# A change to a kernel

A Trainium2 kernel in raw Bass. Each change is traced through the code before it is run; then its result is given, and at the end why.

## The inputs

The reference program's inputs, by name, type and shape:

~~~text
L0_attn_x: float32 [16, 256, 128]
L0_attn_phazor_init_re: float32 [128]
L0_attn_phazor_init_im: float32 [128]
L0_attn_phazor_angle: float32 [128]
L0_attn_ln_minus_ln_phazor_abs: float32 [128]
L0_attn_last_conv_re: float32 [128]
L0_attn_last_conv_im: float32 [128]
L0_attn_ln_phazor_scale: float32 [128]
L0_ffn_router: float32 [128, 8]
L0_ffn_experts_gate: float32 [8, 128, 64]
L0_ffn_experts_up: float32 [8, 128, 64]
L0_ffn_experts_down: float32 [8, 64, 128]
L0_ffn_shared_gate: float32 [128, 128]
L0_ffn_shared_up: float32 [128, 128]
L0_ffn_shared_down: float32 [128, 128]
L1_attn_gamma: float32 [128]
L1_attn_w_q: float32 [128, 1024]
L1_attn_w_kv: float32 [128, 2048]
L1_attn_null_kv: float32 [16, 4, 64]
L1_attn_q_scale: float32 [64]
L1_attn_k_scale: float32 [64]
L1_attn_w_out: float32 [1024, 128]
L1_ffn_router_w: float32 [128, 4]
L1_ffn_router_b: float32 [4]
L1_ffn_load_balancer: float32 [4]
L1_ffn_sw_w1: float32 [128, 512]
L1_ffn_sw_w3: float32 [128, 512]
L1_ffn_sw_w2: float32 [512, 128]
L1_ffn_me_eq_w: float32 [128, 128]
L1_ffn_me_eq_b: float32 [128]
L1_ffn_me_wv: float32 [128, 128]
L1_ffn_me_bv: float32 [128]
L1_ffn_me_wo: float32 [128, 128]
L1_ffn_me_bo: float32 [128]
L1_ffn_me_c1w: float32 [128, 256]
L1_ffn_me_c1b: float32 [256]
L1_ffn_me_c2w: float32 [256, 128]
L1_ffn_me_c2b: float32 [128]
L1_ffn_ce_syn_w: float32 [128, 128]
L1_ffn_ce_syn_b: float32 [128]
L1_ffn_ce_wv: float32 [128, 128]
L1_ffn_ce_bv: float32 [128]
L1_ffn_ce_wo: float32 [128, 128]
L1_ffn_ce_bo: float32 [128]
L1_ffn_ce_n1g: float32 [128]
L1_ffn_ce_n1b: float32 [128]
L1_ffn_ce_f1w: float32 [128, 256]
L1_ffn_ce_f1b: float32 [256]
L1_ffn_ce_f2w: float32 [256, 128]
L1_ffn_ce_f2b: float32 [128]
L1_ffn_ce_n2g: float32 [128]
L1_ffn_ce_n2b: float32 [128]
L1_ffn_ce_gen_w: float32 [128, 128]
L1_ffn_ce_gen_b: float32 [128]
L1_ffn_ml_w1: float32 [128, 512]
L1_ffn_ml_b1: float32 [512]
L1_ffn_ml_w2: float32 [512, 128]
L1_ffn_ml_b2: float32 [128]
~~~

## The kernel

This version passes the check below. Parts that the changes do not touch are left out, as marked.

~~~python
from contextlib import ExitStack
import numpy as np
from concourse import mybir
F32 = mybir.dt.float32
F32R = mybir.dt.float32r
I32 = mybir.dt.int32
U32 = mybir.dt.uint32
ALU = mybir.AluOpType
ACT = mybir.ActivationFunctionType
AX_X = mybir.AxisListType.X
P = 128
EPS = 1e-5
# ... lines 13 to 87 left out
f_end_stats a_scores.6 a_scores.7 l_dstats.0 l_dstats.1 l_astats.0 a_o.0 l_astats.1 a_o.1
# ... lines 89 to 92 left out
a_m.0 a_m.1 a_k.0 a_null f_turn.0 f_turn.1 a_k.1 f_ce.0 f_ce.1 f_sw.0 a_t.0 a_kr.0 a_m.2 f_sw.1 f_me.0 a_k.2 f_ceT
f_sw.2 f_relu.0 f_relu.1 a_k.3 f_sw.3 f_ce2 a_t.1 a_kr.1 a_m.3 a_kt a_v.0 f_ce2T l_turn2 f_ml.0 f_ml.1 a_t.2 f_me.1
f_ml.2 f_ml.3 a_v.1 a_t.3 f_out.0 a_v.2 f_out.1 l_turn3 f_out.2 a_v.3 l_route a_scores.0 l_g.0 f_out.3 a_nT
a_scores.1 l_g.1 l_u.0 a_mix.0 a_scores.2 l_u.1 l_cT a_mix.1 a_scores.3 l_g.2 l_c.0 a_mix.2 a_scores.4 l_u.2 l_c.1
l_g.3 a_mix.3 a_scores.5 l_u.3 l_c.2 a_mix.4 a_scores.6 l_c.3 l_g.4 l_u.4 a_mix.5 a_scores.7 a_mix.6 l_down.0
l_down.1 l_down.2 l_down.3 a_mix.7 a_out.0 a_out.1 l_x.0 l_x.1
""",
    "DVE": """
f_stats.0 f_stats.1 a_ss.0 f_apply.0 f_apply.1 a_null a_ss.1 f_turn.0 f_turn.1 a_u.0 f_ce f_hid.0 f_ce_apply f_route
f_hid.1 a_ss.2 a_u.1 f_hid.2 a_u.2 f_ce2 f_hid.3 f_ce2_apply a_kss f_pick a_ss.3 l_turn2 a_u.3 l_res a_nexp l_norm
l_turn3 f_out.0 l_route f_out.1 l_pick f_out.2 l_hg.0 f_out.3 a_nT l_hu.0 l_coef a_mix.0 l_hg.1 a_mix.1 l_cT
f_end_stats l_hc.0 l_hu.1 l_hg.2 a_mix.2 l_hc.1 l_hu.2 a_mix.3 l_hg.3 l_hu.3 l_hc.2 a_mix.4 a_mix.5 l_hg.4 l_hu.4
l_hc.3 f_end a_mix.6 l_dstats.0 l_dstats.1 l_end.0 a_mix.7 l_end.1 l_astats.1 l_astats.0 a_o.0 l_aapply.1 l_aapply.0
a_end.0 l_xl.0 a_o.1 l_xl.1 a_end.1
""",
    "ACT": """
a_m.0 a_m.1 a_k.0 f_turn.0 f_turn.1 a_k.1 f_sw.0 a_t.0 a_m.2 f_sw.1 f_me.0 f_ceT f_sw.2 a_k.2 f_relu.0 f_relu.1
a_k.3 f_sw.3 f_pick a_t.1 a_ks a_m.3 a_v.0 f_ce2T f_ml.0 f_ml.1 a_t.2 f_me.1 f_ml.2 f_ml.3 a_v.1 a_t.3 a_nexp a_v.2
l_turn3 a_v.3 a_scores.0 l_g.0 l_exp a_scores.1 l_g.1 a_scores.2 l_cT a_scores.3 l_g.2 a_scores.4 l_g.3 a_scores.5
a_scores.6 l_g.4 a_scores.7 l_x.0 l_x.1
""",
    "POOL": """
f_stats.1 f_stats.0 a_ss.0 f_ce a_ss.1 a_keep f_ce_apply a_ss.2 f_ce2 a_kss.0.0 a_ss.3 l_turn2 a_kss.0.1 l_res
f_bias a_kss.1.0 a_kss.1.1 a_scores.0 a_scores.1 a_scores.2 a_scores.3 a_scores.4 a_scores.5 a_scores.6 f_end_stats
a_scores.7 l_dstats.0 l_dstats.1 l_astats.1 l_astats.0 a_o.0 a_o.1
""",
}
LAST_A = {
# ... lines 121 to 144 stand in the diff
LAST_F = {
    "PE": """
f_warm.1 f_swa f_mea.1 f_mea.0 f_turn.1 f_ce.1 f_me.0 f_sw.0 f_me.1 f_ml.0 f_sw.1 f_ml.1 f_ml.2 f_ceT f_ml.3 f_sw.2
f_relu.0 f_relu.1 f_sw.3 f_ce2 f_out.0 f_out.1 f_ce2T f_out.2 f_gen.0 f_out.3 f_gen.1
""",
    "DVE": """
f_stats.1 f_apply.1 f_turn.1 f_ce f_route f_ce_apply f_hid.0 f_pick f_hid.1 f_hid.2 f_hid.3 f_ce2 f_ce2_apply
f_out.0 f_out.1 f_out.2 f_gen.0 f_zstats.0 f_out.3 f_gen.1 f_zstats.1 f_zend.0 f_zend.1
""",
    "ACT": """
f_turn.1 f_me.0 f_sw.0 f_me.1 f_ml.0 f_ml.1 f_pick f_ceT f_ml.2 f_sw.1 f_sw.2 f_relu.0 f_relu.1 f_sw.3 f_ml.3 f_ce2T
""",
    "POOL": """
f_stats.1 f_ce f_ce_apply f_bias f_ce2 f_zstats.0 f_zstats.1
# ... lines 159 to 162 left out
        self.sem, self.per = sem, per
    def at(self, g, n=None):
        return g * self.per + (self.per if n is None else n)
# ... lines 166 to 173 left out
        self.scale, self.add = (1.0 + EPS, EPS * EPS) if twice else (1.0, EPS)
# ... lines 175 to 182 left out
        self.scale, self.add = (1.0 + EPS, EPS * EPS) if twice else (1.0, EPS)
def program(nc, a, out):
    x = a["L0_attn_x"]
    B, L, D = x.shape
    SEQ = 2
    G = B // SEQ
    T = SEQ * L // P
    N = T * P
    H, DH, NULLS = 16, 64, 2
# ... lines 192 to 195 left out
    J1 = I1 // P
    E1 = a["L1_ffn_router_w"].shape[1]
# ... lines 198 to 203 left out
    U = 8
    QW = 4
    with ExitStack() as ctx:
# ... lines 207 to 212 left out
        bank = [ctx.enter_context(nc.psum_tensor(f"bank{i}", [P, 512], F32)) for i in range(8)]
# ... lines 214 to 244 left out
        w0_down = sb("w0_down", [P, J0 + 1, P])
# ... lines 246 to 250 left out
        ones = sb("ones", [P, 32])
# ... lines 252 to 263 left out
        w_ml2 = sb("w_ml2", [P, J1, P])
        b_me = sb("b_me", [P, 2])
        b_f1 = sb("b_f1", [P, 2])
        b_ml = sb("b_ml", [P, J1])
# ... lines 268 to 271 left out
        xin = sb("xin", [P, T, D])
        xn = sb("xn", [P, T, D])
        x1 = sb("x1", [P, T, D])
# ... lines 275 to 282 left out
        conv = sb("conv", [P, 4, N])
        ce_rows = sb("ce_rows", [P, T, D])
# ... lines 285 to 296 left out
        square = sb("square", [P, 4, 512])
# ... lines 298 to 302 left out
        kT = sb("kT", [P, 8, N])
# ... lines 304 to 307 left out
        den = sb("den", [P, 2 * QW])
# ... lines 309 to 319 left out
        square_flat = square[:].rearrange("p k n -> p (k n)")
# ... lines 321 to 324 left out
        def early(pr, j):
            return pr[:, 2 * j::4 - j, :]
        def late(pr, j):
            return pr[:, 2 * j + 1, :]
        k_square = [unit[:, i // 2, i % 2, :] for i in range(4)]
        k_sums = k_square[0]
        k_sumsq = k_square[1][:, 0:T * H].rearrange("p (t h) -> p t h", h=H)
        mixed_flat = mixed[:].rearrange("p t c -> p (t c)").rearrange("p (j n) -> p j n", n=N)
        hid_sw = [mixed_flat[:, j, :] for j in range(4)]
        hid_me = [mixed_flat[:, 4 + j, :] for j in range(2)]
        hid_relu = [mixed_flat[:, 6 + j, :] for j in range(2)]
        null_rows, null_T = hid_relu[1], hid_sw[3]
        hid_ml = [square[:, j, :] for j in range(4)]
        null_slots = null_p[:, :, :, 0:QW * NULLS].rearrange("p t i (q n) -> p t q i n", n=NULLS)
        den_rows, rec_cols = bank[7][:, 2 * P:4 * P], hid_sw[0][:, 2 * P:4 * P]
        late_probs = []
        for v in (unit_flat[:, 5 * N:5 * N + 2 * PH], square_flat[:, 0:2 * PH]):
            blocks = v.rearrange("p (m i q) -> p m i q", m=2, q=P)
            late_probs.append((blocks[:, :, 4:6, :], blocks[:, :, 1:4:2, :]))
        late_sum = [hid_sw[1 + i].rearrange("p (m j q) -> p m j q", m=2, q=P) for i in range(2)]
        ce_res = x4[:]
        w_f_raw = [v[:].rearrange("p t d -> p (t d)") for v in (x4m, x4, x3)]
        outT = qT
# ... lines 348 to 480 left out
        a_nexp = signal("a_nexp", 1)
        a_sq = signal("a_sq", 2 * T)
        a_ss = signal("a_ss", 2 * T)
# ... lines 484 to 487 left out
        a_kss = signal("a_kss", 1)
# ... lines 489 to 492 left out
        a_exp = signal("a_exp", 2 * H)
        a_mask = signal("a_mask", 2 * H)
        a_late = signal("a_late", U)
        a_nT = signal("a_nT", 1)
# ... lines 497 to 501 left out
        a_pv = signal("a_pv", U)
        a_mix = signal("a_mix", 4 * U)
        a_out = signal("a_out", 2)
# ... lines 505 to 508 left out
        f_pick = signal("f_pick", 10 + 2 * T)
# ... lines 510 to 513 left out
        f_hid = signal("f_hid", 2 * J1)
        f_me = signal("f_me", 2)
        f_meg = signal("f_meg", 2)
        f_ml = signal("f_ml", J1)
        f_mlg = signal("f_mlg", J1)
        f_ce = signal("f_ce", 4)
# ... lines 520 to 523 left out
        f_relu = signal("f_relu", 2)
# ... lines 525 to 528 left out
        f_bias = signal("f_bias", 5)
        f_eb = signal("f_eb", E1 * T)
# ... lines 531 to 536 left out
        def unit_of(c):
            return divmod(c, U // SEQ)
# ... lines 539 to 543 left out
        def units_ahead(text):
            steps_ahead = [s[0] for s in table(text)]
            return steps_ahead[:steps_ahead.index("e_turn1")].count("a_mix")
# ... lines 547 to 551 left out
        def turn_bank(g, h):
            return bank[5 - h if ending(g) else 4 + h]
        def ending(g):
            return g == G - 1
        def sw_banks(g, j):
            return (bank[0], bank[1]) if ending(g) and j % 2 else (bank[4], bank[5])
        def me_bank(g, j):
            return bank[2 + j] if ending(g) else bank[7]
        def ml_bank(g, j):
            return bank[2 + j % 2] if ending(g) else bank[4 + j % 2]
        def mix_bank(g, t):
            return bank[(4, 5, 0, 1)[t]] if ending(g) else bank[4 + t]
        def gen_bank(h):
            return bank[2 + h]
        def tanh_l0(g):
            return x2[:].rearrange("p t d -> p (t d)") if g == 0 else hid_relu[0]
        def xm_full(g):
            return xin[:].rearrange("p t d -> p (t d)") if ending(g) else conv[:, 2, :]
        def tanh_f(g, j):
            return (kT[:, 0, :], conv[:, 0, :])[j % 2] if ending(g) else conv[:, 1, :]
# ... lines 572 to 580 stand in the diff
            return slice(2 * h * P, 2 * h * P + 2 * P)
        def rows3(ap):
            return ap.rearrange("p (t d) -> p t d", t=T)
        POOL_TIME, POOL_IDENT = 1, 4
        POOL_SEL = POOL_IDENT + 7
# ... lines 586 to 593 left out
        def plan(name, steps):
            play(steps, table(PROLOGUE[name]), e=0, l=0)
            play(steps, table(FIRST[name]), e=2, l=1, a=0, E=1)
            for i in range(1, G - 2):
                play(steps, table(MIDDLE[name]), e=i + 2, l=i + 1, a=i, f=i - 1)
# ... lines 599 to 606 stand in the diff
            return isinstance(g, int)
        def first(g):
            return known(g) and g == 0
        xv = x.rearrange("(g s) (b p) d -> g p (s b) d", s=SEQ, p=P)
        ov = out.rearrange("(g s) (b p) d -> g p (s b) d", s=SEQ, p=P)
# ... lines 612 to 616 left out
        loads1 = [
# ... lines 618 to 622 left out
            (w0_down[:, 0:J0, :], a["L0_ffn_experts_down"].rearrange("e d h -> (e d) h").rearrange("(j p) h -> p j h", p=P)),
            (w0_down[:, J0, :], a["L0_ffn_shared_down"]),
# ... lines 625 to 662 left out
        def _(sp):
            def load_x(g):
                sp.wait_ge(n_y.steps.sem, n_y.steps.at(g - 1))
                sp.dma_start(xin[:], xv[g]).then_inc(x_loaded.sem, 16)
# ... lines 667 to 689 left out
            for h in range(2):
                sp.wait_ge(n_z.steps[h].sem, n_z.steps[h].at(0))
                sp.dma_start(ov[G - 1][:, 2 * h:2 * h + 2, :], x4[:, 2 * h:2 * h + 2, :]).then_inc(last_stored, 16)
            sp.wait_ge(stored.sem, stored.at(G - 1))
            sp.wait_ge(last_stored, 32)
        @block.gpsimd
        def _(pool):
# ... lines 697 to 780 left out
            def conv_gains(g):
                if first(g):
                    pool.wait_ge(conv_set, 1)
                for k, w in enumerate((conv_a, conv_b)):
# ... lines 785 to 787 left out
                    pool.tensor_tensor(conv[:, k, :].rearrange("p (s t) -> p s t", s=SEQ),
                                       conv[:, 2 + k, :].rearrange("p (s t) -> p s t", s=SEQ),
# ... lines 790 to 797 left out
            def norms(g, t):
                pool.wait_ge(a_ss.sem, a_ss.at(g, 2 * t + 2))
                pool.tensor_tensor(rnorm[:, 1, t, :], sumsq[:, t % 2, :], minus_half[:], ALU.pow).then_inc(a_root.sem, 1)
            def k_norms(g, b, part):
                pool.wait_ge(a_kss.sem, a_kss.at(g))
                ts = slice(2 * b, 2 * b + 2)
                hs = slice(H // 2 * part, H // 2 * (part + 1))
                pool.tensor_tensor(rnorm[:, 0, ts, hs], k_sumsq[:, ts, hs], minus_half[:, hs].unsqueeze(1).to_broadcast([P, 2, H // 2]),
                                   ALU.pow).then_inc(a_kroot.sem, 1)
            def mask(g, c):
                for s in range(2):
                    h = 2 * c + s
                    pool.wait_ge(a_exp.sem, a_exp.at(g, 2 * h + 2))
                    for step, tile in ((1, 0), (-1, 1)):
                        pd = probs[h % 4][:, tile:4:2, :]
                        pool.affine_select(out=pd, in_=pd, compare_op=ALU.is_ge, fill=0.0, base=0,
                                           pattern=[[0, 2], [step, P]], channel_multiplier=-step).then_inc(a_mask.sem, 1)
                pool.wait_ge(a_mask.sem, a_mask.at(g, 4 * c + 4))
                if c > 1:
# ... lines 817 to 826 stand in the diff
                pool.tensor_tensor(ce_res, ce_rows[:], row_g1[:].unsqueeze(1).to_broadcast([P, T, D]), ALU.mult).then_inc(f_res.sem, 1)
                pool.wait_ge(f_res.sem, f_res.at(g, 1))
# ... lines 829 to 835 stand in the diff
                terms = mix_terms(g)
                mix_bias = terms[0]
                for e in range(1, E1):
                    if e == E1 - 1:
                        pool.wait_ge(f_bias.sem, f_bias.at(g, e))
                    pool.tensor_tensor(terms[e - 1], row_out[:, e - 1, :].unsqueeze(1).to_broadcast([P, T, D]),
                                       pick1[:, 0, :, e:e + 1].to_broadcast([P, T, D]), ALU.mult).then_inc(f_bias.sem, 1)
                    if e > 1:
                        pool.wait_ge(f_bias.sem, f_bias.at(g, 2 * e - 2))
                        pool.tensor_tensor(mix_bias, mix_bias, terms[e - 1], ALU.add).then_inc(f_bias.sem, 1)
            plan("POOL", {
                "s_sel": s_sel, "s_conv": s_conv, "s_last": s_last, "s_slopes": s_slopes, "s_fill": s_fill, "s_colb": s_colb, "s_kvlo": s_kvlo, "s_null": null_pads, "s_scale": null_norms,
                "e_stats": root(n_x), "e_scan": conv_gains, "l_turn2": root(n_y), "l_res": root(n_l), "l_dstats": half_root(n_d),
                "l_astats": half_root(n_a), "a_keep": keep_x2, "a_ss": norms, "a_kss": k_norms, "a_scores": mask, "a_o": half_root(n_o),
                "f_stats": half_root(n_m), "f_ce": root(n_c), "f_ce_apply": ce_residual2, "f_ce2": root(n_c2),
                "f_bias": weigh_biases, "f_end_stats": root(n_f), "f_zstats": lambda g, h: half_root(n_z)(0, h),
            })
        @block.scalar
        def _(act):
# ... lines 855 to 858 left out
            act.dma_start(xin[:], xv[0]).then_inc(x0_loaded, 16)
            for dst, src in loads1[:BESIDE]:
                act.dma_start(dst, src).then_inc(loaded1, 16)
            def s_phase():
                act.wait_ge(loaded0, 16 * 3)
                made_by(act.activation(col["decay"], col["lnabs"], ACT.Exp))
                act.wait_ge(z_made, 1)
                made_by(act.activation(col["r"], col["nz"], ACT.Exp))
# ... lines 867 to 883 left out
            def s_w0():
# ... lines 885 to 887 left out
                act.activation(w0_down[:], w0_down[:], ACT.Copy, scale=0.5).then_inc(w0_rest, 1)
# ... lines 889 to 960 left out
            def exps0(g):
                act.wait_ge(l_pick.sem, l_pick.at(g, 2 + 2 * T))
                act.activation(exp0[:], exp0[:], ACT.Exp).then_inc(l_exp.sem, 1)
# ... lines 964 to 973 left out
            def xa_cols(g, h):
                act.wait_ge(l_xt.sem, l_xt.at(g, h + 1))
                act.activation(xaT.hi[:, half(h)], down_bank(g, h)[:, half(h)], ACT.Copy).then_inc(l_xc.sem, 1)
            def projected(g, t):
# ... lines 978 to 984 left out
                for k in range(2):
                    act.wait_ge(a_took.sem, a_took.at(g, use("m", t, k) + 1))
                    if t >= 2:
                        act.wait_ge(a_ss.sem, a_ss.at(g, 2 * (t - 2) + 1))
                    elif not first(g):
                        act.wait_ge(a_ss.sem, a_ss.at(g - 1, 2 * (t + 2) + 1))
                    act.activation(square[:, 2 * (t % 2) + k, :], unit[:, t % 2, 2 + k, :], ACT.Square).then_inc(a_sq.sem, 1)
            def flat_k(g, i):
                for k in range(2):
# ... lines 994 to 996 left out
                    act.activation(kT[:, k_pair(i, k), :], bank[n % 3][:], ACT.Copy)
# ... lines 998 to 1015 left out
            def null_exps(g):
                act.wait_ge(a_nullc.sem, a_nullc.at(g))
                if first(g):
                    act.wait_ge(pads_zeroed, 2)
                for k in range(NULLS):
                    last = act.activation(null_slots[:, :, :, :, k], null_s[:, :, :, k].rearrange("p t (q i) -> p t q i", i=QW), ACT.Exp)
# ... lines 1022 to 1027 stand in the diff
                    m = 2 * c + s
                    pr = probs[m % 4]
# ... lines 1030 to 1036 stand in the diff
                            last = act.activation(early(pr, j)[:, 1, :], k0[:, 1, :], ACT.Exp, bias=bias_k0b[:, h:h + 1], scale=by)
                        else:
                            last = act.activation(early(pr, j), k0, ACT.Exp, bias=bias_k0[:, h:h + 1], scale=by)
                    last.then_inc(a_exp.sem, 1)
                    act.wait_ge(a_s.sem, a_s.at(g, 6 * c + 6))
# ... lines 1042 to 1048 stand in the diff
                act.wait_ge(f_turned.sem, f_turned.at(g, h + 1))
                act.activation(xm_full(g)[:, half(h)], turn_bank(g, h)[:, half(h)], ACT.Copy).then_inc(f_cols.sem, 1)
                act.activation(xm.hi[:, half(h)], turn_bank(g, h)[:, half(h)], ACT.Copy).then_inc(f_high.sem, 1)
            def f_route(g):
                act.wait_ge(f_pick.sem, f_pick.at(g, 3 + 2 * T))
                act.activation(gap1[:], gap1[:], ACT.Tanh, scale=0.5).then_inc(f_gap.sem, 1)
            def f_sw(g, j):
                act.wait_ge(f_gu.sem, f_gu.at(g, j + 1))
                act.activation(tanh_f(g, j), sw_banks(g, j)[0][:], ACT.Tanh, scale=0.5).then_inc(f_tanh.sem, 1)
            def f_me_(g, j):
                act.wait_ge(f_me.sem, f_me.at(g, j + 1))
                act.activation(hid_me[j], me_bank(g, j)[:], ACT.Gelu, bias=b_me[:, j:j + 1]).then_inc(f_meg.sem, 1)
            def f_ml_(g, j):
                act.wait_ge(f_ml.sem, f_ml.at(g, j + 1))
                if j == 0 and not (known(g) and g == G - 1):
                    act.wait_ge(a_ss.sem, a_ss.at(g + 1))
                act.activation(hid_ml[j], ml_bank(g, j)[:], ACT.Gelu, bias=b_ml[:, j:j + 1]).then_inc(f_mlg.sem, 1)
            def f_ce_apply(g):
                act.wait_ge(f_ce.sem, f_ce.at(g, 3))
                act.activation(ce_T, bank[6][:], ACT.Copy).then_inc(f_cec.sem, 1)
            def f_relu_(g, j):
                act.wait_ge(f_r.sem, f_r.at(g, j + 1))
                act.activation(hid_relu[j], bank[6 + j][:], ACT.Relu, bias=b_f1[:, j:j + 1]).then_inc(f_relu.sem, 1)
            def f_ce2_apply(g):
                act.wait_ge(f_gT.sem, f_gT.at(g))
                act.activation(ce_T, bank[6][:], ACT.Copy).then_inc(f_cec.sem, 1)
            plan("ACT", {
# ... lines 1076 to 1078 left out
                "l_x": xa_cols, "a_m": projected, "a_k": flat_k, "a_ks": k_cols, "a_t": flat, "a_v": values, "a_nexp": null_exps,
                "a_scores": score_exps,
                "f_turn": f_apply, "f_pick": f_route, "f_sw": f_sw, "f_me": f_me_, "f_ml": f_ml_,
                "f_cet": f_ce_apply, "f_relu": f_relu_, "f_ce2t": f_ce2_apply,
            })
        @block.vector
        def _(dve):
# ... lines 1086 to 1221 left out
            def half_residual(norm, g, h, dst, normed, res):
                dve.wait_ge(norm.steps[h].sem, norm.steps[h].at(g, 7))
                ts = slice(2 * h, 2 * h + 2)
                V.tensor_tensor(dst[:, ts, :], normed[:, ts, :], res[:, ts, :], ALU.add).then_inc(norm.steps[h].sem, 1)
# ... lines 1226 to 1233 left out
            def e_scan(g):
# ... lines 1235 to 1241 left out
                for k in range(2):
                    dve.wait_ge(l_conv.sem, l_conv.at(g, 1 + k))
                    V.tensor_tensor_scan(conv[:, 2 + k, :], decay_row[:], conv[:, k, :], 0.0, ALU.mult, ALU.add).then_inc(l_conv.sem, 1)
            def e_sum(g):
                dve.wait_ge(l_gain.sem, l_gain.at(g))
                V.tensor_tensor(conv[:, 0, :], conv[:, 0, :], conv[:, 1, :], ALU.add).then_inc(l_conv.sem, 1)
# ... lines 1248 to 1263 left out
            def low(part, full):
                V.tensor_tensor(part.lo, full, part.hi.bitcast(F32), ALU.subtract).then_inc(l_low.sem, 1)
# ... lines 1266 to 1274 left out
            def l_route(g):
                s = l_pick
                dve.wait_ge(l_routed.sem, l_routed.at(g, 1))
                parts = bank[3][:, 0:T * 16].rearrange("p (t k e) -> p t e k", k=2, e=8)
                V.tensor_reduce(logit0[:], parts, AX_X, ALU.add).then_inc(s.sem, 1)
# ... lines 1280 to 1330 left out
            def a_null(g):
                dve.wait_ge(a_nulls.sem, a_nulls.at(g))
                parts = bank[3][:, 0:2 * T * H * NULLS].rearrange("p (t k c) -> p t c k", k=2, c=H * NULLS)
                V.tensor_reduce(null_s[:].rearrange("p t h n -> p t (h n)"), parts, AX_X, ALU.add).then_inc(a_nullc.sem, 1)
# ... lines 1335 to 1345 left out
            def a_ksums(g):
# ... lines 1347 to 1349 left out
                V.tensor_scalar(k_sumsq.rearrange("p t (c j) -> p t c j", j=4),
                                bank[3][:].rearrange("p (t c j) -> p t c j", t=T, j=32)[:, :, :, 0:4],
                                1e-24, 1.0 / 64.0, ALU.max, ALU.mult).then_inc(a_kss.sem, 1)
# ... lines 1353 to 1364 left out
            def a_nrows_(g):
                dve.wait_ge(a_nT.sem, a_nT.at(g))
# ... lines 1367 to 1370 left out
            def a_mixes(g, c):
                s = a_mix
# ... lines 1373 to 1377 left out
                blocks = slice(8 * b, 8 * b + 8)
                dve.wait_ge(s.sem, s.at(g, 4 * c + 1))
                V.tensor_tensor(den[:], den_rows[:, 0::32], null_sum[:, blocks, q], ALU.add).then_inc(a_tot.sem, 1)
                if q == 0 and b:
                    dve.wait_ge(a_nshare.sem, a_nshare.at(g, b))
                dve.wait_ge(a_tot.sem, a_tot.at(g, c + 1))
                V.reciprocal(recip[:, q, :], den[:]).then_inc(s.sem, 1)
                dve.wait_ge(s.sem, s.at(g, 4 * c + 2))
# ... lines 1386 to 1392 stand in the diff
                    parts = recip[:].rearrange("p q k -> p k q").unsqueeze(3).to_broadcast([P, 2 * QW, QW, NULLS])
                    V.tensor_tensor(share, share, parts, ALU.mult).then_inc(a_nshare.sem, 1)
                    dve.wait_ge(a_nshare.sem, a_nshare.at(g, b + 1))
                    V.transpose(null_T[:, half(b)], null_rows[:, half(b)]).then_inc(a_nn.sem, 1)
            def a_out_(g, h):
                dve.wait_ge(a_out.sem, a_out.at(g, h + 1))
                half_stats(n_o, g, h, lambda t: out_bank(g, h)[:, t * P:(t + 1) * P])
            def a_end(g, h):
# ... lines 1401 to 1405 left out
            def f_stats(g, h):
# ... lines 1407 to 1410 left out
            def f_lows(g, h):
                dve.wait_ge(f_high.sem, f_high.at(g, h + 1))
                V.tensor_tensor(xm.lo[:, half(h)], turn_bank(g, h)[:, half(h)], xm.hi[:, half(h)].bitcast(F32), ALU.subtract).then_inc(f_low.sem, 1)
            def f_ce_(g):
                for b in range(2):
                    dve.wait_ge(f_ce.sem, f_ce.at(g, b + 1))
                    V.tensor_tensor(ce_rows[:, 2 * b:2 * b + 2, :], ce_and_logits(b)[:, :, 0:P], row_ce[:].unsqueeze(1).to_broadcast([P, 2, D]), ALU.add).then_inc(f_ced.sem, 1)
                dve.wait_ge(f_ced.sem, f_ced.at(g, 2))
                stats(n_c, g, lambda t: ce_rows[:, t, :])
            def f_ce_apply(g):
                apply(n_c, g, ce_rows, lambda t: ce_rows[:, t, :])
            def f_ce2(g):
                dve.wait_ge(f_ce.sem, f_ce.at(g))
                dve.wait_ge(f_res.sem, f_res.at(g))
                V.tensor_tensor(ce_rows[:], rows3(bank[6][:]), ce_res, ALU.add).then_inc(f_ced.sem, 1)
                dve.wait_ge(f_ced.sem, f_ced.at(g, 3))
                stats(n_c2, g, lambda t: ce_rows[:, t, :])
            def f_ce2_apply(g):
                apply(n_c2, g, ce_rows, lambda t: ce_rows[:, t, :])
            def f_route(g):
                s = f_pick
                for b in range(2):
                    dve.wait_ge(f_ce.sem, f_ce.at(g, b + 1))
# ... lines 1434 to 1458 left out
            def f_sw(g, j):
# ... lines 1460 to 1465 left out
            def f_out(g, t):
                dve.wait_ge(f_e.sem, f_e.at(g, t + 1))
                if t == 0:
                    dve.wait_ge(f_bias.sem, f_bias.at(g))
                acc = mixed_out(g)[:, t, :]
                for n, e in enumerate((0, 1, 3) if ending(g) else range(E1)):
                    if n:
                        dve.wait_ge(f_eb.sem, f_eb.at(g, (3 if ending(g) else E1) * t + n))
                    V.scalar_tensor_tensor(out=acc, in0=mix_bank(g, t)[:, e * P:(e + 1) * P], scalar=pick1[:, 0, t, e:e + 1],
                                           in1=acc if n else mix_terms(g)[0][:, t, :], op0=ALU.mult, op1=ALU.add).then_inc(f_eb.sem, 1)
            def f_gen_(g, h):
                dve.wait_ge(f_gen.sem, f_gen.at(0, h + 1))
                dve.wait_ge(f_eb.sem, f_eb.at(g, 3 * (2 * h + 2)))
                for t in tiles(h):
                    V.scalar_tensor_tensor(out=x1[:, t, :], in0=gen_bank(h)[:, t * P:(t + 1) * P], scalar=pick1[:, 0, t, 2:3],
                                           in1=x1[:, t, :], op0=ALU.mult, op1=ALU.add).then_inc(f_gend.sem, 1)
# ... lines 1482 to 1488 left out
            def f_end_stats(g):
                dve.wait_ge(f_eb.sem, f_eb.at(g))
                stats(n_f, g, lambda t: x4m[:, t, :])
            def f_end(g):
# ... lines 1493 to 1508 left out
        def _(pe):
# ... lines 1510 to 1518 left out
            def turn(dst, src):
                for t in range(4):
                    last = nc.tensor.transpose(dst[:, t * P:(t + 1) * P], src(t), ident[:])
# ... lines 1522 to 1537 left out
            def s_turn():
                pe.wait_ge(loaded2, 16 * LOADS2)
                for i in range(2):
                    last = nc.tensor.transpose(bank[0][:, (i + 1) * P:(i + 2) * P], ce_raw[i], ident[:])
                for f in range(2):
                    for j in range(QW):
                        last = mm(bank[0][32 * j:32 * j + 32, 3 * P + 32 * f:3 * P + 32 * f + 32], nv_rows[:, 32 * f:32 * f + 32], ident[0:32, 0:32],
                                  start=True, stop=True)
                last.then_inc(pe_made, 1)
# ... lines 1547 to 1550 left out
                for i in range(3):
                    last = nc.tensor.transpose(bank[7][:, i * P:(i + 1) * P], me_raw[i], ident[:])
                last.then_inc(pe_made, 1)
# ... lines 1554 to 1567 left out
            def s_fold4(part):
# ... lines 1569 to 1580 left out
                else:
# ... lines 1582 to 1590 left out
                    for c in range(8):
                        last = mm(fold_cols[:, 8 + 4 * c:12 + 4 * c], wqT[:, c, :], nk_zT[:, 4 * c:4 * c + 4], start=True, stop=True)
                    last.then_inc(pe_made, 1)
            def e_turn1(g):
# ... lines 1595 to 1597 left out
                elif g >= 2:
# ... lines 1599 to 1601 left out
                    elif g >= 3:
                        pe.wait_ge(f_eb.sem, f_eb.at(g - 3))
                turn(bank[7], lambda t: xn[:, t, :]).then_inc(l_turned.sem, 1)
            def l_turn2(g):
                if known(g) and g == 1:
                    pe.wait_ge(all_set, 1)
                if g:
                    pe.wait_ge(a_kss.sem, a_kss.at(g - 1))
                pe.wait_ge(l_conv.sem, l_conv.at(g))
                turn(bank[3], lambda t: conv[:, 0, t * P:(t + 1) * P]).then_inc(l_turned.sem, 1)
            def l_turn3(g):
                pe.wait_ge(n_l.steps.sem, n_l.steps.at(g))
                turn(bank[3], lambda t: xn[:, t, :]).then_inc(l_turned.sem, 1)
            def l_route(g):
                pe.wait_ge(l_low.sem, l_low.at(g, 1))
                for t in range(T):
                    last = mm_twin(bank[3][:, 16 * t:16 * t + 16], xlT[:, t * P:(t + 1) * P], w0_router)
                last.then_inc(l_routed.sem, 1)
            def without_f(g):
                return known(g) and g < 2
            def l_cT(g):
                pe.wait_ge(l_coefd.sem, l_coefd.at(g))
                if not without_f(g):
                    pe.wait_ge(f_eb.sem, f_eb.at(g - 2, 3 * E1))
                for t in range(T):
                    last = nc.tensor.transpose(bank[6][0:E0, t * P:(t + 1) * P], pick0[:, 0, t, :], ident[:])
                last.then_inc(l_routed.sem, 1)
            def l_g_(g, j):
                if j:
                    pe.wait_ge(l_hg.sem, l_hg.at(g, j))
                elif not without_f(g):
                    pe.wait_ge(f_eb.sem, f_eb.at(g - 2, E1))
                mm3(bank[4][:], w0_gate[:, j * P:(j + 1) * P], xlT).then_inc(l_g.sem, 1)
            def l_u_(g, j):
                if j:
                    pe.wait_ge(l_hu.sem, l_hu.at(g, j))
                elif not without_f(g):
                    pe.wait_ge(f_eb.sem, f_eb.at(g - 2, 2 * E1))
# ... lines 1640 to 1646 left out
            def l_down_(g, t):
# ... lines 1648 to 1650 left out
                for j in range(J0 + 1):
                    last = mm(down_bank(g, t // 2)[:, t * P:(t + 1) * P], hid0[:, j, t * P:(t + 1) * P], w0_down[:, j, :],
                              start=(j == 0), stop=(j == J0))
                last.then_inc(l_down.sem, 1)
            def half_turn(dst, h, src):
                for t in tiles(h):
                    last = nc.tensor.transpose(dst[:, t * P:(t + 1) * P], src[:, t, :], ident[:])
                return last
            def mirror_odd(dst, ts, src):
                for t in ts:
                    last = nc.tensor.transpose(dst[:, t * P:(t + 1) * P], src(t), ident[:, ::-1] if t % 2 else ident[:])
# ... lines 1662 to 1665 left out
            def a_null(g):
# ... lines 1667 to 1672 left out
                for t in range(T):
                    last = mm_twin(bank[3][:, 64 * t:64 * t + 64], xaT[:, t * P:(t + 1) * P], w_nk)
                last.then_inc(a_nulls.sem, 1)
# ... lines 1676 to 1678 left out
            def a_m(g, t):
# ... lines 1680 to 1688 left out
            def a_k(g, i):
# ... lines 1690 to 1697 left out
            def a_kr(g, r):
# ... lines 1699 to 1701 left out
                for c in range(4):
                    last = mm(bank[3][32 * c:32 * c + 32, :], sel_k[:, r, :], k_square[c], start=(r == 0), stop=(r == 1),
                              skip_group_check=True)
                last.then_inc(a_ksum.sem, 1)
# ... lines 1706 to 1708 left out
            def a_t(g, t):
# ... lines 1710 to 1714 left out
            def a_v(g, t):
                for k in range(2):
                    n = use("v", t, k)
                    free(g, n)
                    mm3(bank[n % 3][:], xaT[:, t * P:(t + 1) * P],
                        w_kv[:, H * DH + 512 * k:H * DH + 512 * k + 512]).then_inc(a_put.sem, 1)
# ... lines 1721 to 1739 stand in the diff
                early_keys(0, 0, 0)
                early_keys(0, 0, 1)
                late_keys(1, 1, 0).then_inc(a_odd1.sem, 1)
                late_keys(1, 1, 1).then_inc(a_odd1.sem, 1)
                early_keys(1, 0, 0)
# ... lines 1745 to 1754 left out
            def a_nT_(g):
                pe.wait_ge(a_nexp.sem, a_nexp.at(g))
                if ending(g):
# ... lines 1758 to 1760 left out
                mirror_odd(bank[3], range(T), lambda t: null_p[:, t, :, :].rearrange("p i r -> p (i r)")).then_inc(a_nT.sem, 1)
            def a_mix_(g, c):
                b, q = unit_of(c)
                quad = [(slice(32 * i, 32 * i + 32), QW * q + i, probs[(2 * c + i % 2) % 4], i // 2) for i in range(QW)]
                pe.wait_ge(a_mask.sem, a_mask.at(g, 4 * c + 4))
                if c:
                    pe.wait_ge(a_tot.sem, a_tot.at(g, c))
                elif first(g):
                    pe.wait_ge(all_set, 1)
                else:
# ... lines 1771 to 1790 stand in the diff
                        mm(parts[f][rs, 0:P], val[:, 2 * b, h, fs], early(pr, j)[:, 0, :], start=True, stop=True, skip_group_check=True)
                    for rs, h, pr, j in quad:
                        mm(parts[f][rs, P:2 * P], val[:, 2 * b, h, fs], early(pr, j)[:, 1, ::-1], start=True, stop=False, skip_group_check=True)
                    for rs, h, pr, j in quad:
                        last = mm(parts[f][rs, P:2 * P], val[:, 2 * b + 1, h, fs], late(pr, j)[:, ::-1], start=False, stop=True, skip_group_check=True)
                last.then_inc(a_pv.sem, 1)
# ... lines 1797 to 1803 stand in the diff
                for t in tiles(h):
                    ts = slice(t * P, (t + 1) * P)
                    for c in range(8):
                        mm(out_bank(g, h)[:, ts], outT[:, c, ts], w_out[:, c, :], start=(c == 0), stop=False)
                    if t == 2 * h:
                        pe.wait_ge(a_nn.sem, a_nn.at(g, h + 1))
                    last = mm(out_bank(g, h)[:, ts], null_T[:, ts], w_nulls[:], start=False, stop=True)
                last.then_inc(a_out.sem, 1)
            def f_turn(g, h):
# ... lines 1813 to 1816 left out
                if not ending(g) and h == 0:
                    pe.wait_ge(l_low.sem, l_low.at(g + 1, 3))
                half_turn(turn_bank(g, h), h, x4m).then_inc(f_turned.sem, 1)
            def f_ce_(g, h):
                pe.wait_ge(f_cols.sem, f_cols.at(g, h + 1))
                if not ending(g) and h == 0:
                    pe.wait_ge(l_low.sem, l_low.at(g + 1))
                for t in tiles(h):
                    last = mm(ce_and_logits(h)[:, t % 2, :], xm_full(g)[:, t * P:(t + 1) * P], w_cr[:], start=True, stop=True)
                last.then_inc(f_ce.sem, 1)
            def f_sw(g, j):
                js = slice(j * P, (j + 1) * P)
# ... lines 1829 to 1831 left out
                elif not ending(g):
                    pe.wait_ge(f_hid.sem, f_hid.at(g, 2 * j))
                elif j >= 2:
                    pe.wait_ge(f_hid.sem, f_hid.at(g, 2 * j - 2))
# ... lines 1836 to 1848 left out
            def f_me_(g, j):
# ... lines 1850 to 1852 left out
                elif j:
                    pe.wait_ge(f_meg.sem, f_meg.at(g, 1))
                    pe.wait_ge(f_relu.sem, f_relu.at(g, 2))
                else:
                    pe.wait_ge(f_pick.sem, f_pick.at(g, 2))
                    pe.wait_ge(f_ced.sem, f_ced.at(g, 2))
                cols = half(1) if ending(g) else slice(0, N)
                mm(me_bank(g, j)[:, cols], w_me[:, js], xm_full(g)[:, cols], start=True, stop=True).then_inc(f_me.sem, 1)
            def f_ml_(g, j):
# ... lines 1862 to 1864 left out
                elif j < 2:
                    pe.wait_ge(f_hid.sem, f_hid.at(g))
                else:
                    pe.wait_ge(f_mlg.sem, f_mlg.at(g, j - 1))
                mm3(ml_bank(g, j)[:], w_ml1[:, js], xm).then_inc(f_ml.sem, 1)
            def f_ce_apply(g):
                pe.wait_ge(n_c.steps.sem, n_c.steps.at(g))
                if ending(g):
                    pe.wait_ge(f_pick.sem, f_pick.at(g, 2))
                turn(bank[6], lambda t: ce_rows[:, t, :]).then_inc(f_ce.sem, 1)
            def f_relu_(g, j):
                js = slice(j * P, (j + 1) * P)
                pe.wait_ge(f_cec.sem, f_cec.at(g, 1))
                if ending(g) and j:
                    pe.wait_ge(f_pick.sem, f_pick.at(g, 2))
                    pe.wait_ge(f_ced.sem, f_ced.at(g, 2))
                elif j:
                    pe.wait_ge(f_meg.sem, f_meg.at(g, 1))
                mm(bank[6 + j][:], w_f1[:, js], ce_T, start=True, stop=True).then_inc(f_r.sem, 1)
            def f_ce2(g):
                pe.wait_ge(f_relu.sem, f_relu.at(g))
                for t in range(T):
                    ts = slice(t * P, (t + 1) * P)
                    for j in range(2):
                        last = mm(bank[6][:, ts], hid_relu[j][:, ts], w_f2[:, j, :], start=(j == 0), stop=(j == 1))
                last.then_inc(f_ce.sem, 1)
            def f_ce2_apply(g):
                pe.wait_ge(n_c2.steps.sem, n_c2.steps.at(g))
                turn(bank[6], lambda t: ce_rows[:, t, :]).then_inc(f_gT.sem, 1)
            def f_out(g, t):
                ts = slice(t * P, (t + 1) * P)
                if t == 0:
                    pe.wait_ge(f_mlg.sem, f_mlg.at(g))
                    pe.wait_ge(f_meg.sem, f_meg.at(g))
                    if ending(g):
                        pe.wait_ge(f_hid.sem, f_hid.at(g))
                    else:
                        pe.wait_ge(f_cec.sem, f_cec.at(g))
                out_b = mix_bank(g, t)
                for j in range(J1):
                    mm(out_b[:, 0:P], hid_sw[j][:, ts], w_sw2[:, j, :], start=(j == 0), stop=(j == J1 - 1))
                for j in range(2):
                    mm(out_b[:, P:2 * P], hid_me[j][:, ts], w_c2[:, j, :], start=(j == 0), stop=(j == 1))
                if not ending(g):
                    mm(out_b[:, 2 * P:3 * P], ce_T[:, ts], w_gen[:], start=True, stop=True)
                for j in range(J1):
                    done = mm(out_b[:, 3 * P:], hid_ml[j][:, ts], w_ml2[:, j, :], start=(j == 0), stop=(j == J1 - 1))
                done.then_inc(f_e.sem, 1)
            def f_gen_(g, h):
                pe.wait_ge(f_cec.sem, f_cec.at(g))
                pe.wait_ge(f_mlg.sem, f_mlg.at(g))
                for t in tiles(h):
                    done = mm(gen_bank(h)[:, t * P:(t + 1) * P], ce_T[:, t * P:(t + 1) * P], w_gen[:], start=True, stop=True)
                done.then_inc(f_gen.sem, 1)
            plan("PE", {
# ... lines 1920 to 1922 left out
                "l_x": l_x, "a_null": a_null, "a_m": a_m, "a_k": a_k, "a_kr": a_kr, "a_kt": a_kt, "a_t": a_t, "a_v": a_v,
                "a_scores": a_scores, "a_nt": a_nT_, "a_mix": a_mix_, "a_out": a_out_,
                "f_turn": f_turn, "f_swa": f_sw_ahead, "f_mea": f_me_ahead, "f_ce": f_ce_, "f_sw": f_sw, "f_me": f_me_, "f_ml": f_ml_,
                "f_cet": f_ce_apply, "f_relu": f_relu_, "f_ce2": f_ce2, "f_ce2t": f_ce2_apply, "f_out": f_out, "f_gen": f_gen_,
# ... lines 1927 to 1943 left out
~~~

## The check

Each version is built for the chip and then run in the instruction-level simulator with its race detector on. The run must end, and the outputs must be finite and agree with the reference within bounds. A version can fail by a data race, a semaphore race, a deadlock, NaN or inf, wrong values, a read of memory that it has not written, or a refusal by the build. The simulator fills memory that was never written with NaN and refuses most reads of bytes that still belong to an earlier tile.

## Change 1, to the kernel above

~~~diff
--- before.py
+++ after.py
@@ -121,24 +121,24 @@
     "PE": """
 a_m.0 a_m.1 a_null a_k.0 a_k.1 f_turn.0 f_turn.1 f_ce.0 f_ce.1 f_sw.0 a_t.0 a_m.2 a_k.2 f_sw.1 a_kr.0 f_me.0 f_ceT
 f_sw.2 a_k.3 f_relu.0 f_relu.1 a_t.1 f_sw.3 a_m.3 a_v.0 a_kr.1 f_ce2 a_kt a_t.2 f_ml.0 a_v.1 f_me.1 a_t.3 f_ml.1
-f_ce2T f_ml.2 a_v.2 f_ml.3 a_v.3 f_out.0 f_out.1 a_scores.0 f_out.2 f_out.3 a_scores.1 a_nT a_mix.0 a_scores.2
-a_mix.1 a_scores.3 a_mix.2 a_scores.4 a_mix.3 a_scores.5 a_mix.4 a_scores.6 a_mix.5 a_scores.7 a_out.0 a_mix.6
-a_mix.7 a_out.1 F_turn.0 F_ce.0
+f_ce2T f_ml.2 a_v.2 f_ml.3 a_v.3 a_scores.0 a_nT f_out.0 f_out.1 a_scores.1 f_out.2 f_out.3 a_scores.2 a_mix.0
+a_scores.3 a_mix.1 a_scores.4 a_mix.2 a_scores.5 a_mix.3 a_scores.6 a_mix.4 a_scores.7 a_mix.5 a_out.0 a_mix.6 a_mix.7
+a_out.1 F_turn.0 F_ce.0
 """,
     "DVE": """
 f_stats.1 f_stats.0 a_ss.0 f_apply.0 f_apply.1 a_ss.1 f_turn.0 f_turn.1 a_u.0 f_ce f_hid.0 f_route a_null f_ce_apply
-f_hid.1 a_ss.2 a_u.1 f_hid.2 a_u.2 f_hid.3 a_ss.3 f_ce2 a_kss a_u.3 f_ce2_apply f_pick f_out.0 f_out.1 f_out.2
-a_nexp f_out.3 a_nT a_mix.0 f_end_stats a_mix.1 a_mix.2 a_mix.3 a_mix.4 a_mix.5 f_end a_o.0 a_mix.6 a_mix.7 a_end.0
+f_hid.1 a_ss.2 a_u.1 f_pick f_hid.2 a_u.2 f_hid.3 a_ss.3 f_ce2 a_kss a_u.3 f_ce2_apply a_nexp a_nT f_out.0 f_out.1
+f_out.2 f_out.3 f_end_stats a_mix.0 a_mix.1 a_mix.2 f_end a_mix.3 a_mix.4 a_mix.5 a_o.0 a_mix.6 a_mix.7 a_end.0
 F_stats.0 F_apply.0 a_o.1 F_turn.0 a_end.1
 """,
     "ACT": """
-a_m.0 a_m.1 a_k.0 f_turn.0 f_turn.1 a_k.1 f_sw.0 a_t.0 a_m.2 f_sw.1 f_me.0 f_ceT a_k.2 f_sw.2 a_k.3 a_t.1 f_relu.0
-f_relu.1 f_sw.3 a_m.3 a_ks a_v.0 a_t.2 f_ml.0 a_v.1 f_pick a_t.3 f_ml.1 f_ce2T f_ml.2 f_me.1 a_v.2 f_ml.3 a_v.3
-a_scores.0 a_nexp a_scores.1 a_scores.2 a_scores.3 a_scores.4 a_scores.5 a_scores.6 a_scores.7 F_turn.0
+a_m.0 a_m.1 a_k.0 f_turn.0 f_turn.1 a_k.1 f_sw.0 a_t.0 a_m.2 f_sw.1 f_pick f_me.0 f_ceT a_k.2 f_sw.2 a_k.3 a_t.1 f_relu.0
+f_relu.1 f_sw.3 a_m.3 a_ks a_v.0 a_t.2 f_ml.0 a_v.1 a_t.3 f_ml.1 f_ce2T f_ml.2 f_me.1 a_v.2 f_ml.3 a_v.3
+a_nexp a_scores.0 a_scores.1 a_scores.2 a_scores.3 a_scores.4 a_scores.5 a_scores.6 a_scores.7 F_turn.0
 """,
     "POOL": """
-f_stats.0 f_stats.1 a_ss.0 a_ss.1 f_ce f_ce_apply a_ss.2 a_ss.3 f_ce2 a_kss.0.0 a_kss.0.1 f_bias a_kss.1.0 a_kss.1.1
-a_scores.0 a_scores.1 a_keep f_end_stats a_scores.2 a_scores.3 a_scores.4 a_scores.5 a_scores.6 a_scores.7 a_o.0
+f_stats.0 f_stats.1 a_ss.0 a_ss.1 f_ce a_keep f_ce_apply a_ss.2 f_bias a_ss.3 f_ce2 a_kss.0.0 a_kss.0.1 a_kss.1.0 a_kss.1.1
+a_scores.0 a_scores.1 f_end_stats a_scores.2 a_scores.3 a_scores.4 a_scores.5 a_scores.6 a_scores.7 a_o.0
 F_stats.0 a_o.1
 """,
 }
@@ -572,9 +572,13 @@
         def mixed_out(g):
             return x1 if ending(g) else x4m
         def mix_terms(g):
+            if g >= G - 2:
+                return [rows3(conv[:, k, :]) for k in ((1, 2, 3) if ending(g) else (0, 3, 3))]
+            return (ce_rows[:], ce_res, ce_res)
+        def late_home(g, c):
             if ending(g):
-                return [conv[:, k, :].rearrange("p (t d) -> p t d", t=T) for k in (1, 2, 3)]
-            return (ce_rows[:], ce_res, ce_res)
+                return conv[:, 1 + c % 2, :].rearrange("p (m j q) -> p m j q", m=2, q=P)
+            return late_sum[c % 2]
         def tiles(h):
             return range(2 * h, 2 * h + 2)
         def half(h):
@@ -599,8 +603,8 @@
             play(steps, table(LAST_L[name]), l=G - 1, a=G - 2, f=G - 3)
             play(steps, table(LAST_A[name]), a=G - 1, f=G - 2, F=G - 1)
             play(steps, table(LAST_F[name]), f=G - 1)
-        def pv_bank(g, c):
-            return bank[4 if ending(g) and c % 2 else 3]
+        def score_banks(g, c):
+            return bank[4:7] if ending(g) and c and c % 2 == 0 else bank[0:3]
         def turn1_unit(g):
             return units_ahead(FIRST["PE"] if g == 0 else MIDDLE["PE"]) if g < G - 2 else None
         def known(g):
@@ -817,10 +821,10 @@
                     pool.wait_ge(a_den.sem, a_den.at(g, c - 1))
                 elif first(g):
                     pool.wait_ge(all_set, 1)
-                else:
+                elif not ending(g):
                     pool.wait_ge(f_e.sem, f_e.at(g - 1))
                     pool.wait_ge(a_den.sem, a_den.at(g - 1))
-                pool.tensor_tensor(late_sum[c % 2], late_probs[c % 2][0], late_probs[c % 2][1], ALU.add).then_inc(a_late.sem, 1)
+                pool.tensor_tensor(late_home(g, c), late_probs[c % 2][0], late_probs[c % 2][1], ALU.add).then_inc(a_late.sem, 1)
             def ce_residual2(g):
                 pool.wait_ge(stored.sem, stored.at(g))
                 pool.wait_ge(n_c.steps.sem, n_c.steps.at(g))
@@ -829,7 +833,7 @@
                 pool.tensor_tensor(ce_res, ce_res, row_res[:].unsqueeze(1).to_broadcast([P, T, D]), ALU.add).then_inc(f_res.sem, 1)
             def weigh_biases(g):
                 pool.wait_ge(f_coefd.sem, f_coefd.at(g))
-                if not ending(g):
+                if g < G - 2:
                     pool.wait_ge(f_gT.sem, f_gT.at(g))
                 if not (known(g) and g >= G - 2):
                     pool.wait_ge(n_l.steps.sem, n_l.steps.at(g + 2))
@@ -1022,6 +1026,9 @@
                 last.then_inc(a_nexp.sem, 1)
             def score_exps(g, c):
                 b, _ = unit_of(c)
+                home = score_banks(g, c)
+                if ending(g) and c > 1:
+                    act.wait_ge(a_pv.sem, a_pv.at(g, c - 1))
                 if c % 2 == 0:
                     act.wait_ge(a_kroot.sem, a_kroot.at(g, c // 2 + 1))
                 for s in range(2):
@@ -1030,7 +1037,7 @@
                     act.wait_ge(a_s.sem, a_s.at(g, 6 * c + (6 if s else 2)))
                     for j in range(2):
                         h = head_of(m, j)
-                        k0 = bank[s][:, 2 * P * j:2 * P * (j + 1)].rearrange("p (k q) -> p k q", k=2)
+                        k0 = home[s][:, 2 * P * j:2 * P * (j + 1)].rearrange("p (k q) -> p k q", k=2)
                         by = rnorm[:, 0, 2 * b, h:h + 1]
                         if h < STEEP:
                             act.activation(early(pr, j)[:, 0, :], k0[:, 0, :], ACT.Exp, bias=bias_k0[:, h:h + 1], scale=by)
@@ -1042,7 +1049,7 @@
                     for j in range(2):
                         h = head_of(m, j)
                         by = rnorm[:, 0, 2 * b + 1, h:h + 1]
-                        last = act.activation(late(pr, j), bank[2][:, 2 * P * s + P * j:2 * P * s + P * (j + 1)], ACT.Exp,
+                        last = act.activation(late(pr, j), home[2][:, 2 * P * s + P * j:2 * P * s + P * (j + 1)], ACT.Exp,
                                               bias=bias_k1[:, h:h + 1], scale=by)
                     last.then_inc(a_exp.sem, 1)
             def f_apply(g, h):
@@ -1386,7 +1393,7 @@
                 V.transpose(rec_cols.rearrange("p (n i) -> p n i", i=32), recip[:, q, :].unsqueeze(2).to_broadcast([P, 2 * QW, 32])).then_inc(s.sem, 1)
                 dve.wait_ge(s.sem, s.at(g, 4 * c + 3))
                 dve.wait_ge(a_pv.sem, a_pv.at(g, c + 1))
-                V.tensor_tensor(outT[:, 2 * q:2 * q + 2, half(b)], pv_bank(g, c)[:].rearrange("p (f n) -> p f n", f=2),
+                V.tensor_tensor(outT[:, 2 * q:2 * q + 2, half(b)], bank[3][:].rearrange("p (f n) -> p f n", f=2),
                                 rec_cols.unsqueeze(1).to_broadcast([P, 2, 2 * P]), ALU.mult).then_inc(s.sem, 1)
                 if q == U // SEQ - 1:
                     share = null_rows.rearrange("p (k r) -> p k r", r=32)[:, blocks, 0:QW * NULLS].rearrange("p k (q n) -> p k q n", n=NULLS)
@@ -1721,19 +1728,24 @@
             def a_scores(g, c):
                 if c == 0:
                     pe.wait_ge(a_took.sem, a_took.at(g))
+                elif not ending(g) or c == 1:
+                    pe.wait_ge(a_exp.sem, a_exp.at(g, 4 * c))
+                elif c == 2:
+                    pe.wait_ge(f_eb.sem, f_eb.at(g - 1, 3 * E1))
                 else:
-                    pe.wait_ge(a_exp.sem, a_exp.at(g, 4 * c))
+                    pe.wait_ge(a_exp.sem, a_exp.at(g, 4 * c - 4))
                 seq = seq_of(2 * c)
+                home = score_banks(g, c)
                 def part(i):
                     return 2 * (c % 4) + i, seq
                 def early_keys(s, i, k):
                     rs, cs, (p, b), n = slice(64 * s, 64 * s + 64), slice(64 * k, 64 * k + 64), part(i), 2 * P - 64 * k
-                    return mm(bank[s][cs, 2 * P * (i + 1) - n:2 * P * (i + 1)], kT[rs, p, 2 * P * b + 64 * k:2 * P * b + 64 * k + 64],
+                    return mm(home[s][cs, 2 * P * (i + 1) - n:2 * P * (i + 1)], kT[rs, p, 2 * P * b + 64 * k:2 * P * b + 64 * k + 64],
                               qT[rs, p, 2 * P * (b + 1) - n:2 * P * (b + 1)], start=True, stop=True)
                 def late_keys(s, i, k):
                     rs, cs, (p, b), n = slice(64 * s, 64 * s + 64), slice(64 * k, 64 * k + 64), part(i), 64 * k + 64
                     tile1 = 2 * P * b + P
-                    return mm(bank[2][cs, 2 * P * s + P * i:2 * P * s + P * i + n], kT[rs, p, tile1 + 64 * k:tile1 + 64 * k + 64],
+                    return mm(home[2][cs, 2 * P * s + P * i:2 * P * s + P * i + n], kT[rs, p, tile1 + 64 * k:tile1 + 64 * k + 64],
                               qT[rs, p, tile1:tile1 + n], start=True, stop=True)
                 late_keys(1, 0, 1)
                 late_keys(1, 0, 0)
@@ -1771,20 +1783,18 @@
                     pe.wait_ge(f_eb.sem, f_eb.at(g - 1))
                 if c == turn1_unit(g):
                     pe.wait_ge(l_conv.sem, l_conv.at(g + 2, 2))
-                if ending(g) and c > 1:
-                    pe.wait_ge(a_mix.sem, a_mix.at(g, 4 * c - 4))
-                elif c and not ending(g):
-                    pe.wait_ge(a_mix.sem, a_mix.at(g, 4 * c))
                 den = bank[7][:, 0:2 * P]
-                parts = [pv_bank(g, c)[:, 2 * P * f:2 * P * (f + 1)] for f in range(2)]
+                parts = [bank[3][:, 2 * P * f:2 * P * (f + 1)] for f in range(2)]
                 for rs, h, pr, j in quad:
                     mm(den[rs, 0:P], ones[:], early(pr, j)[:, 0, :], start=True, stop=True, skip_group_check=True)
                 pe.wait_ge(a_late.sem, a_late.at(g, c + 1))
                 for i, (rs, h, pr, j) in enumerate(quad):
-                    last = mm(den[rs, P:2 * P], ones[:], late_sum[c % 2][:, i % 2, j, ::-1], start=True, stop=True, skip_group_check=True)
+                    last = mm(den[rs, P:2 * P], ones[:], late_home(g, c)[:, i % 2, j, ::-1], start=True, stop=True, skip_group_check=True)
                 last.then_inc(a_den.sem, 1)
                 if c == 0:
                     pe.wait_ge(a_nrows.sem, a_nrows.at(g, 1))
+                else:
+                    pe.wait_ge(a_mix.sem, a_mix.at(g, 4 * c))
                 for f in range(2):
                     fs = slice(32 * f, 32 * f + 32)
                     for rs, h, pr, j in quad:
@@ -1797,7 +1807,9 @@
             def a_out_(g, h):
                 if h == 0:
                     pe.wait_ge(a_mix.sem, a_mix.at(g, 4 * (U // 2)))
-                    if not ending(g):
+                    if ending(g):
+                        pe.wait_ge(a_exp.sem, a_exp.at(g, 4 * U - 4))
+                    else:
                         pe.wait_ge(l_hu.sem, l_hu.at(g + 1))
                 else:
                     pe.wait_ge(a_mix.sem, a_mix.at(g))
~~~

### Trace

1. The diff, in order.
   - LAST_A tables. PE moves a_scores.0 and a_nT before f_out.0, and puts a_scores.1 between f_out.1 and f_out.2. DVE moves f_pick, a_nexp and a_nT earlier and a_mix.0 later. ACT moves f_pick and a_nexp earlier. POOL moves a_keep and f_bias earlier.
   - `mix_terms`: G-2 now uses conv 0, 3, 3. `late_home` is new: conv 1 and 2 for the ending group.
   - `pv_bank` goes (bank 3 always). `score_banks` is new: banks 4-6 for c = 2, 4, 6 when ending.
   - Pool `mask`: the waits on `f_e` and `a_den` of g-1 go when ending. `weigh_biases`: the `f_gT` wait goes for G-2.
   - ACT `score_exps`: reads `home`, and gains an `a_pv` wait for c > 1.
   - DVE `a_mixes`: reads bank 3.
   - PE `a_scores`: new waits. `a_mix_`: waits moved. `a_out_`: gains a wait on `a_exp` 28.

2. Bias terms at G-2. `f_bias` has 5 increments, so E1 = 4. e=1 writes conv 0. e=2 writes conv 3 and adds it (count 3). e=3 waits for 3 before rewriting conv 3, then waits for 4 before its add. At G-2, `tanh_f` uses conv 1 and `xm_full` uses conv 2, so 0 and 3 are not shared with them. The last reader of conv 0 is `l_turn2` of G-1; Pool has since passed the roots of n_y and n_l, whose statistics follow it. DVE `f_out` waits `f_bias.at(g)` at t=0. Closed.

3. Do the moved f_pick and f_bias form a cycle? ACT f_pick waits for `f_pick` 3+2T from DVE f_route, which sits before f_hid.1. DVE f_pick comes after f_hid.1 and a_u.1; ACT f_sw.1 precedes its own f_pick. Pool's f_bias then waits for `f_coefd` and holds up only a_ss.3 and later work, which DVE needs after f_pick. No cycle in the printed lines. The bodies of f_pick and keep_x2 are left out, but LAST_L already plays a_keep between a_ss.1 and f_ce_apply.

4. `late_home` for c=0 writes conv 1. Can f_hid of G-2 still be reading tanh there? PE f_ml.0 waits `f_hid.at(g)`, ACT f_ml follows from it, and ACT a_scores.0 follows that; Pool waits `a_exp`. For c=1, conv 2 is read by f_me.1, and ACT waited for that before its scores. For c > 1, `a_den.at(g, c-1)` covers unit c-2. Removing the `f_e` wait opens nothing here, since hid_sw[1] and hid_sw[2] are no longer written.

5. Score banks. Each unit gives 4 `a_exp`.
   - c=1 reuses banks 0-2 and waits 4.
   - c=2 takes banks 4-6 and waits `f_eb` 12, i.e. tiles 0-2 of f_out, whose banks are 4, 5, 6.
   - c=3 waits 8, unit 1 done. c=4 waits 12, unit 2 done. c=7 waits 24, unit 5 done.
   
   Bank 7 for `den` waits all of `f_eb`. The corners that early_keys and late_keys skip hold finite f_out results, because f_out wrote all 512 columns. Matches.

6. Bank 3 in a_mix. c=0 waits `a_nrows`; c ≥ 1 waits `a_mix` 4c, which is DVE's read of the previous unit. a_out.1 waits for all of `a_mix` before LAST_F reuses bank 3. `out_bank` is left out; the new wait for 28 frees banks 4-6 after unit 6. The ACT wait `a_pv.at(g, c-1)` for c=2 needs a_mix.0, which PE issues after a_scores.2; that step needs no ACT result of unit 2, so there is no cycle.

7. a_nT moved before f_out. It ends in null_rows = hid_relu[1], whose last reader is PE f_ce2, earlier on PE. null_T = hid_sw[3] and rec_cols in hid_sw[0] are written by DVE a_mix steps after DVE f_out.3, which has waited for `f_e`. Safe.

8. What does ACT overwrite when a_scores.1 comes before f_out.2? `late_probs[1]` is a view of `square_flat[:, 0:2 * PH]`, split as (m i q) with m = 2, q = 128. Its slices are 4:6 and 1:4:2, so i = 6 fits the pr layout (early 0, 4 / 2, 5; late 1, 3), and 2*PH = 1536. Pool adds `late_probs[c % 2]` after masking `probs[h % 4]`, so for c=1 probs[2] and probs[3] are columns 0-1535 of `square`. Meanwhile `hid_ml = [square[:, j, :] for j in range(4)]`: columns 0-1535 are hid_ml[0], [1] and [2].

9. Who still reads hid_ml? PE f_out does `mm(out_b[:, 3 * P:], hid_ml[j][:, ts], w_ml2[:, j, :], ...)` for every tile, tiles 2 and 3 included. Old PE order: f_out.2, f_out.3, then a_scores.1. ACT's c=1 exps waited `a_s` 8 and 12, raised after f_out.3, and the Trainium skill (TensorE page) states that matmuls start and complete in program order. That ordered the overwrite after the reads. LAST_L also has f_out.3 before a_scores.1.

10. New PE order: f_out.1, a_scores.1, f_out.2, f_out.3. ACT at c=1 has these waits: `a_pv` only for c > 1; `a_kroot` only for even c; `a_s.at(g, 8)`, then 12. These count score matmuls issued before f_out.2. Nothing on ACT waits on `f_e` or `f_eb`. PE's f_out waits only at t == 0, and DVE's `f_eb` does not gate ACT. So ACT writes exp values into square[0:1536] with no order against PE's reads of hid_ml tiles 2 and 3.

11. Could the left-out tail of a_scores close it? A wait there would stand before f_out.2 in the PE stream and cannot make ACT wait for a later f_out.3. The Pool wait on `f_e` came after the exps, and is now gone for this group. Units c=0 use the unit_flat half, so a_scores.0 moving ahead is not the same fault.

12. Weighing. Conv reuse, score banks, the pv bank and the semaphore counts close. The reordered a_scores.1 leaves an ACT write to `square` unordered with PE reads in f_out.2 and f_out.3 of G-2, on every schedule. Wrong values could follow, but the race detector should meet the unordered pair first. The forecast is a data race on SBUF.

Verdict before the run: it fails with a data race (chance of passing: 5 in 100).

### Result

The version failed with a data race.

~~~text
RaceCondition: Single-core race (core 0)
WRITE(square) without proper synchronization with prior op READ(square) which is PE instruction #5458, but this WRITE is only synchronized with PE instructions through #5443.
Prior Instruction I-14602 :  PE Matmult out=[dt.float32@bank6_set+384:[[512, 128], [1, 128]]] in=[dt.float32@w_ml2_set:[[512, 128], [1, 128]], dt.float32@square_set+256:[[2048, 128], [1, 128]]] start_tensor_calc=True stop_tensor_calc=False tile_size=(128, 128) tile_position=(0, 0) 
Current Instruction I-3511 : ACT Activation out=[dt.float32@square_set+256:[[2048, 128], [384, 2], [1, 128]]] in=[dt.float32@bank0_set+256:[[512, 128], [1, 256]], dt.float32@bias_k0_set+6:[[16, 128], [1, 1]], dt.float32@rnorm_set+6:[[128, 128], [1, 1]], 0] func=ActivationFunctionType.Exp  update:S[a_exp]++1
~~~

## Trying a fix

Steps 8 to 10 found this fault. ACT I-3511 writes `square` from 256, probs[2] of unit 1, while PE #5458 reads hid_ml[0] there for f_out.2 into bank6+384; ACT is ordered only through #5443. ACT must wait for all of `f_e`; that keeps the new PE order.

~~~diff
--- before.py
+++ after.py
@@ -1030,4 +1030,6 @@
                 if ending(g) and c > 1:
                     act.wait_ge(a_pv.sem, a_pv.at(g, c - 1))
+                elif ending(g) and c == 1:
+                    act.wait_ge(f_e.sem, f_e.at(g - 1))
                 if c % 2 == 0:
                     act.wait_ge(a_kroot.sem, a_kroot.at(g, c // 2 + 1))
~~~

The full `f_e` count of G-2 is raised by f_out.3, after every PE read of hid_ml, so all exps of unit 1 come later. No cycle follows: PE reaches f_out.3 after a_scores.1, which needs only unit 0's exps. Later units are behind this wait in ACT's order. The risk left is a second fault hidden behind the first, in the left-out waits or in the regrouped banks. Chance of passing: 84 in 100.

The patched version produced NaN or inf.

~~~text
NonfiniteError: dt.float32@bank6_set+128:[[512, 128], [1, 128]]_acted has 1031 nonfinite elements, 6.292724609375%
~~~

### A second try, on top of the first

The race is gone; it hid this fault. The message names an ACT result from bank6+128, [128, 128], with 1031 nonfinite elements of 16384. That is `late(pr, j)` with s=0, j=1 from `home[2]`, as `score_banks` gives it. `late_keys` with k=0 writes 64 columns, so rows 0-63, columns 64-127 keep f_out.2's `hid_me` product. Step 5 called that corner finite, but `Exp` of it, scaled and biased, can overflow before the mask. `early_keys` with k=1 leaves the same kind of corner in banks 4 and 5. A repair must put scores there before `Exp`. Whole-width key matmuls do so, from `qT` columns that the other k already reads, and every even unit takes them, lest another head's scores stay behind.

~~~diff
--- before.py
+++ after.py
@@ -1739,12 +1739,13 @@
                 seq = seq_of(2 * c)
                 home = score_banks(g, c)
+                cut = 0 if ending(g) and c and c % 2 == 0 else 64
                 def part(i):
                     return 2 * (c % 4) + i, seq
                 def early_keys(s, i, k):
-                    rs, cs, (p, b), n = slice(64 * s, 64 * s + 64), slice(64 * k, 64 * k + 64), part(i), 2 * P - 64 * k
+                    rs, cs, (p, b), n = slice(64 * s, 64 * s + 64), slice(64 * k, 64 * k + 64), part(i), 2 * P - cut * k
                     return mm(home[s][cs, 2 * P * (i + 1) - n:2 * P * (i + 1)], kT[rs, p, 2 * P * b + 64 * k:2 * P * b + 64 * k + 64],
                               qT[rs, p, 2 * P * (b + 1) - n:2 * P * (b + 1)], start=True, stop=True)
                 def late_keys(s, i, k):
-                    rs, cs, (p, b), n = slice(64 * s, 64 * s + 64), slice(64 * k, 64 * k + 64), part(i), 64 * k + 64
+                    rs, cs, (p, b), n = slice(64 * s, 64 * s + 64), slice(64 * k, 64 * k + 64), part(i), P - cut * (1 - k)
                     tile1 = 2 * P * b + P
                     return mm(home[2][cs, 2 * P * s + P * i:2 * P * s + P * i + n], kT[rs, p, tile1 + 64 * k:tile1 + 64 * k + 64],
~~~

With `cut` 0 both halves fill their blocks, so every exponent is a score of its own head under its own key's scale and bias; `affine_select` then zeroes the corner. Outputs stay in their blocks, no semaphore count changes, and the `f_eb` and `a_exp` waits already cover whole banks. The risk left is a later fault hidden so far, such as the left-out `out_bank`; the likely bound on the scores rests on left-out query scaling. Chance of passing: 82 in 100.

The patched version passed the check.

The first try's wait cures the race, and the second run then showed the nonfinite elements. The message does not say where in the block they lie; that they are overflows in the corner is read from the code and borne out by the last run. The last run passes with both patches (not run on a chip). The wait gives up the overlap of unit 1's exps with f_out.2 and f_out.3, but a_scores.1 stays ahead of them on PE. "Every even unit takes them" is too wide: `c and` leaves out unit 0. "A repair must put scores there before `Exp`" is too strict: any content whose scaled and biased exponential stays finite would do. No run tested the wider matmuls of units 4 and 6 alone.

## Why change 1 failed

A count orders a consumer only behind the work issued up to its increment. In the passing kernel f_out.3 preceded a_scores.1, and matmuls complete in program order (Trainium skill, TensorE page), so `a_s` covered the `hid_ml` reads. The skill's overview calls unsynced access by independent engines a real hazard, so a chip could multiply overwritten values (not run).

The second rule: a mask applied after `Exp` does not protect the `Exp` itself, so under this check whatever a skipped corner holds must have a finite exponential, after scale and bias, even though `affine_select` then puts 0.0 there. Before the change the ending group's scores used banks 0-2 alone, where a_v's matmuls had gone (`bank[n % 3]`), and the check passed with those leftovers. Banks 4-6 brought f_out results instead.

The trace in hindsight. The forecast of a data race was right, and steps 8 to 10 decided it. Step 5 was too weak: it counted the corners of banks 4-6 as settled because they hold finite f_out results, but finite inputs do not bound their exponentials, and the second run failed there. Step 12 carries this error on where it says that the score banks close. Step 3, on the moved f_pick and a_keep, and step 2, on who last reads conv 0, rest partly on left-out bodies; step 6 leaves `out_bank` open. The patched version ran to its end with those parts of the change in place and passed, which supports these steps in the simulator without proving the left-out lines.

To carry over. When a step moves ahead of others in one engine's issue table, list which buffers its consumers on other engines overwrite, and check that the semaphore counts they wait for still cover every read and write of those buffers by the steps now issued later. When results move to another bank, check also what the unwritten parts of it hold, and whether the next function of those values stays finite.
